# A change to a kernel

A Trainium2 kernel in raw Bass. Each change is traced through the code before it is run; then its result is given, and at the end why.

## The inputs

The reference program's inputs, by name, type and shape:

~~~text
x: float32 [2, 2048, 512]
itok_B_0_7: int32 [2]
condB_tauraws: float32 [2]
cond_256: float32 [2, 128]
condB_bn2: float32 [2]
cond_1024: float32 [2, 512]
L0_cond_weight: float32 [8, 512, 512]
L0_cond_bias: float32 [8, 512]
L1_cond_tau_ctx: float32 []
L1_cond_Wg: float32 [512, 1024]
L1_cond_bg: float32 [512]
L1_cond_Wn1: float32 [128, 512]
L1_cond_bn1: float32 [128]
L1_cond_Wsoma: float32 [512, 512]
L1_cond_bsoma: float32 [512]
L1_cond_Wtemp: float32 [512, 512]
L1_cond_btemp: float32 [512]
L1_cond_Wout: float32 [512, 512]
L1_cond_gamma: float32 [512]
L1_cond_beta: float32 [512]
~~~

## The kernel

This version passes the check below. Parts that the changes do not touch are left out, as marked.

~~~python
from contextlib import ExitStack
import concourse.bass as bass
from concourse import mybir
P = 128
E = 512
KT = E // P
N = 512
D = 2
BATCH = 2
SEQ = 2048
TPB = SEQ // N
TILES = BATCH * TPB
HI, LO = 0, 1
# ... lines 14 to 18 left out
CTX_ORDER = (2, 3, 0, 1)
# ... lines 20 to 23 left out
V_BG, V_BSOMA, V_BTEMP, V_BN1, V_BLEND = 0, 4, 8, 12, 13
V_COLS = 21
S_COLS = 1 + D
def build(nc, x_t, ids, w_subj, b_subj, w_g, w_n1, w_n2, w_soma, w_temp, w_out, vecs, scal, bn_2, gamma, beta, out):
    mod_dram = nc.dram_tensor("mod_rows", (D * N,), F32).ap()
    out_v = out.rearrange("b (t j p) e -> (b t) j p e", p=P, j=KT)
    with ExitStack() as ctx:
        def sb(name, shape, dt=F32):
            return ctx.enter_context(nc.sbuf_tensor(name, shape, dt))
        def sem(name):
            return ctx.enter_context(nc.semaphore(name))
        wl0 = sb("wl0", [P, KT, 2, E], F32R)
        wg = sb("wg", [P, 2 * KT, 2, E], F32R)
        wn1 = sb("wn1", [P, 1, 2, E], F32R)
        wn2 = sb("wn2", [P, 2, P], F32R)
        wsoma = sb("wsoma", [P, KT, 2, E], F32R)
# ... lines 40 to 42 left out
        ys = sb("ys", [P, KT, 2, N], F32R)
        cts = sb("cts", [P, KT + 2, 2, N], F32R)
        h1s = sb("h1s", [P, 2, N], F32R)
        xraw = sb("xraw", [P, KT, N])
        y = sb("y", [P, KT, N])
        soma = sb("soma", [P, KT, N])
        res = sb("res", [P, KT, E])
        th = sb("th", [P, 2, N])
        tr0 = sb("tr0", [P, 2, N])
        tr1 = sb("tr1", [P, N])
        h1 = sb("h1", [P, N])
        mod_row = sb("mod_row", [D, N])
# ... lines 55 to 59 left out
        vec = sb("vec", [P, V_COLS])
        half_b = sb("half_b", [P, V_BN1])
        bsubj = sb("bsubj", [P, BATCH, KT])
# ... lines 63 to 67 left out
        half_bn2 = sb("half_bn2", [D, 1])
# ... lines 69 to 73 left out
        blend = sb("blend", [P, D, KT])
# ... lines 75 to 77 left out
        tr_last = sb("tr_last", [P, D, KT])
# ... lines 79 to 82 left out
        idt = sb("idt", [1, BATCH], mybir.dt.int32)
        psA = ctx.enter_context(nc.psum_tensor("psA", [P, KT, N], F32))
        psB = ctx.enter_context(nc.psum_tensor("psB", [P, KT, N], F32))
        ids_in, small_in, bsubj_in, affine_in = (sem(f"{n}_in") for n in ("ids", "small", "bsubj", "affine"))
        x0_in = [sem(f"x0_in{c}") for c in range(KT)]
        x_in = sem("x_in")
        w1_in = sem("w1_in")
# ... lines 90 to 95 stand in the diff
        w1_hi, w1_lo = sem("w1_hi"), sem("w1_lo")
        n2_hi, n2_done = sem("n2_hi"), sem("n2_done")
        setup = sem("setup")
        mh_done = sem("mh_done")
        exp_ready, exp_done = sem("exp_ready"), sem("exp_done")
        xh, xl = sem("xh"), sem("xl")
# ... lines 102 to 108 stand in the diff
        mod_sent, mod_done = sem("mod_sent"), sem("mod_done")
        soma_done = sem("soma_done")
        g_th, gated = sem("g_th"), sem("gated")
        trace = sem("trace")
        blended, bl_hi, bl_lo = sem("blended"), sem("bl_hi"), sem("bl_lo")
        t_th, sg_raw, sg_hi, sg_lo = sem("t_th"), sem("sg_raw"), sem("sg_hi"), sem("sg_lo")
        turned, res_in, res_beta = sem("turned"), sem("res_in"), sem("res_beta")
        ln_stats, ln_mv, ln_centred, ln_eps, ln_rstd, result = (
            sem(f"ln_{n}") for n in ("stats", "mv", "centred", "eps", "rstd", "result"))
        def need(eng, semaphore, count):
            if not (isinstance(count, int) and count <= 0):
                eng.wait_ge(semaphore, count)
        def bits(ap):
            return ap.bitcast(F32)
        slices = ([("subj", k, wl0[:, k], 1.0) for k in range(KT)]
                  + [(w_n1, 0, wn1[:, 0], 1.0)]
                  + [(w_soma, k, wsoma[:, k], 1.0) for k in range(KT)]
                  + [(w_g, k, wg[:, k], 1.0) for k in range(2 * KT)]
                  + [(w_temp, k, wtemp[:, k], 1.0) for k in range(KT)]
                  + [(w_out, k, wout[:, k], 0.5) for k in range(KT)])
# ... lines 129 to 134 stand in the diff
        RES_DMAS = KT // PAIR * QUADS
        def tr_slot(c):
            return KT + c if c < 2 else c - 2
        @block.sync
        def _(sp):
            sp.dma_start(idt[:], ids).then_inc(ids_in, 16)
            def load_x0(c):
# ... lines 142 to 159 stand in the diff
                sp.wait_ge(xl, n * KT)
                sp.dma_start(xraw[:], x_t[bass.ds(n, 1)].rearrange("a p k t -> p (a k) t")).then_inc(x_in, 16)
            def store(n):
                for j in range(KT):
                    sp.wait_ge(result, n * KT + j + 1)
                    sp.dma_start(out_v[bass.ds(n, 1), j].rearrange("a p e -> p (a e)"), res[:, j]).then_inc(stored, 16)
            def spread_mod(n):
                need(sp, mod_two, n + 1)
                sp.dma_start(mod_dram.rearrange("(d n) -> d n", d=D), mod_row[:]).then_inc(mod_sent, 16)
                need(sp, mod_sent, (n + 1) * 16)
                need(sp, blended, n * KT)
                sp.dma_start(mod[:].rearrange("p d n -> p (d n)"), mod_dram.partition_broadcast(P)).then_inc(mod_done, 16)
            def residual(n):
                for i in range(KT // PAIR):
                    need(sp, turned, n * KT + (i + 1) * PAIR)
# ... lines 175 to 183 stand in the diff
                spread_mod(n + 1)
                residual(n + 1)
            sp.wait_ge(xl, 4 * KT)
            sp.dma_start(xraw[:], w_subj[bass.ds(sid[1], 1)].rearrange("s k p e -> p (s k) e")).then_inc(w1_in, 16)
            store(2)
            spread_mod(3)
            sp.wait_ge(w1_lo, KT)
            load_x(4)
            residual(3)
            load_x(5)
# ... lines 194 to 196 left out
            with sp.Fori(4, 6) as n:
                load_x(n + 2)
# ... lines 199 to 205 left out
            sp.wait_ge(stored, TILES * KT * 16)
        @block.tensor
        def _(pe):
            def split_mm(dst, w, a, start, stop):
                pe.matmul(dst, w[HI], a[HI], start=start, stop=False)
                pe.matmul(dst, w[HI], a[LO], start=False, stop=False)
                return pe.matmul(dst, w[LO], a[HI], start=False, stop=stop)
            def cols(w, k, o):
                return [w[:, k, h, o * P:(o + 1) * P] for h in (HI, LO)]
            def pair(a, k):
                return [a[:, k, h] for h in (HI, LO)]
            def weights(count):
                pe.wait_ge(w_lo, count)
            def first_subject_layer():
                for k in range(KT - 1):
                    pe.wait_ge(w_hi, AT_L0 + k + 1)
                    pe.wait_ge(xl, k + 1)
                    for o in range(KT):
                        pe.matmul(psB[:, o], cols(wl0, k, o)[HI], xs_sgs[:, k, HI], start=k == 0, stop=False)
                        pe.matmul(psB[:, o], cols(wl0, k, o)[HI], xs_sgs[:, k, LO], start=False, stop=False)
                    weights(AT_L0 + k + 1)
                    for o in range(KT):
                        pe.matmul(psB[:, o], cols(wl0, k, o)[LO], xs_sgs[:, k, HI], start=False, stop=False)
                weights(AT_L0 + KT)
                pe.wait_ge(xl, KT)
                for o in range(KT):
                    split_mm(psB[:, o], cols(wl0, KT - 1, o), pair(xs_sgs, KT - 1), False, True).then_inc(l0_mm, 1)
            def subject_layer(n):
                need(pe, soma_done, n * KT)
                for k in range(KT):
                    need(pe, xl, n * KT + k + 1)
                    for o in range(KT):
                        if k == 0 and o == 2:
                            need(pe, mod_th, n)
# ... lines 240 to 281 stand in the diff
                        weights(AT_TEMP + k + 1)
                    need(pe, bl_lo, n * KT + k + 1)
                    for o in range(KT):
                        if k == 0:
                            need(pe, g_th, n * KT + o + 1)
                        m = split_mm(psA[:, o], cols(wtemp, k, o), pair(cts, tr_slot(k)), k == 0, k == KT - 1)
                        if k == KT - 1:
                            m.then_inc(t_mm, 1)
            def output_layer(n, early):
                def with_high(k, j):
                    a = xs_sgs[:, k, HI, j * P:(j + 1) * P]
                    pe.matmul(psA[:, j], a, wout[:, k, HI], start=k == 0, stop=False)
                    pe.matmul(psA[:, j], a, wout[:, k, LO], start=False, stop=False)
                def with_low(k, j):
                    return pe.matmul(psA[:, j], xs_sgs[:, k, LO, j * P:(j + 1) * P], wout[:, k, HI],
                                     start=False, stop=k == KT - 1)
                for k, row_tiles in enumerate(early):
# ... lines 299 to 307 left out
                for j in range(KT):
                    for k in range(KT):
                        if k >= len(early) or j not in early[k]:
                            with_high(k, j)
# ... lines 312 to 318 stand in the diff
                    subject_layer(n + 1)
                temporal_layer(n, first)
                if not last:
                    hidden(n + 1)
                if first:
                    weights(END)
                output_layer(n, early=(range(KT), range(2) if last else range(KT)))
                if not last:
                    modulation(n + 1)
                    soma_layer(n + 1)
            pe.wait_ge(ident_done, 1)
            for _ in range(WARM_UPS):
# ... lines 331 to 340 stand in the diff
            step(3, boundary=True)
            with pe.Fori(4, TILES - 1) as n:
                step(n)
            step(TILES - 1, last=True)
        @block.scalar
        def _(act):
            act.dma_start(vec[:], vecs).then_inc(small_in, 16)
            act.dma_start(sca[:], scal.partition_broadcast(P)).then_inc(small_in, 16)
# ... lines 349 to 360 stand in the diff
                for c in range(KT):
                    act.activation(xs_sgs[:, c, HI], xraw[:, c], ACT.Copy).then_inc(xh, 1)
            def high_y0():
# ... lines 364 to 369 stand in the diff
                for o in range(KT):
                    need(act, l0_mm, n * KT + o + 1)
                    act.activation(y[:, o], psB[:, o], ACT.Identity, bias=bsubj[:, b, o:o + 1])
                    act.activation(ys[:, o, HI], psB[:, o], ACT.Identity, bias=bsubj[:, b, o:o + 1]).then_inc(y_hi, 1)
            def split_ctx(n, some):
                for i in some:
                    need(act, ctx_raw, n * KT + i + 1)
                    if i == 0:
                        need(act, g_mm, n * KT)
                    if i == 2:
# ... lines 380 to 401 stand in the diff
                    need(act, t_mm, n * KT)
# ... lines 403 to 408 stand in the diff
                    need(act, g_mm, n * KT + o + 1)
                    if o >= 2:
                        need(act, blended, n * KT + o - 1)
                    act.activation(th[:, o % 2], psA[:, o], ACT.Tanh, bias=half_b[:, V_BG + o:V_BG + o + 1], scale=0.5)\
                       .then_inc(g_th, 1)
                    if o >= 1:
                        split_blend(n, o - 1)
                    if o == 1 and late_x is not None:
                        split_x(late_x)
                split_blend(n, KT - 1)
            def temporal_gates(n):
                def gate(i):
                    need(act, t_mm, n * KT + i + 1)
                    if i < 2:
                        need(act, blended, n * KT + i + 3)
                    else:
                        need(act, res_in, (n + 1) * RES_DMAS * 16)
                    act.activation(gate_slots[i], psA[:, i], ACT.Tanh,
                                   bias=half_b[:, V_BTEMP + i:V_BTEMP + i + 1], scale=0.5).then_inc(t_th, 1)
                def high(i):
                    need(act, sg_raw, n * KT + i + 1)
                    act.activation(xs_sgs[:, i, HI], gate_slots[i], ACT.Copy).then_inc(sg_hi, 1)
                gate(0)
                gate(1)
                high(0)
                gate(2)
                gate(3)
# ... lines 436 to 441 stand in the diff
                        act.wait_ge(diag_done, KT + k + 1)
                        if k == 0:
                            need(act, l0_mm, n * KT + KT)
                        act.activation(wl0[:, k, HI], xraw[:, k], ACT.Copy).then_inc(w1_hi, 1)
                    gates(n, late_x=n + 1)
                else:
                    if not last:
                        split_x(n + 1)
                    gates(n)
                if not last:
                    make_y(n + 1, b_next)
                    split_ctx(n + 1, (0, 1))
                temporal_gates(n)
                if not last:
                    hidden(n + 1)
                    split_ctx(n + 1, (2, 3))
                    modulation(n + 1)
                    soma_act(n + 1)
            def high_x0(k):
                act.wait_ge(x0_in[k], 16)
                act.activation(xs_sgs[:, k, HI], xraw[:, k], ACT.Copy).then_inc(xh, 1)
            high_x0(0)
            for k in range(KT):
                split_weight(k)
                if k + 1 < KT:
                    high_x0(k + 1)
                if k == KT - 2:
                    act.wait_ge(exp_ready, 1)
                    act.activation(exps[:], sca[:], ACT.Exp).then_inc(exp_done, 1)
                    act.activation(bexp[:], bexp[:], ACT.Exp).then_inc(exp_done, 1)
                    act.activation(unused[:], sca[:, 0:1], ACT.Gelu)
            for i in range(AT_N1, AT_SOMA + 3):
                split_weight(i)
# ... lines 475 to 501 stand in the diff
            with act.Fori(4, TILES - 1) as n:
                step(n, 1)
            step(TILES - 1, 1, last=True)
        @block.gpsimd
        def _(pool):
            def add_beta(n):
                need(pool, sg_lo, n * KT + KT)
                need(pool, res_in, (n + 1) * RES_DMAS * 16)
                for j in range(KT):
                    pool.tensor_tensor(res[:, j], res[:, j], beta_b[:], ALU.add).then_inc(res_beta, 1)
            def inv_std(n):
                need(pool, result, n * KT)
                for j in range(KT):
                    need(pool, ln_mv, n * KT + j + 1)
                    pool.tensor_tensor(veps[:, j:j + 1], mv[:, j, 1:2], eps[:], ALU.add).then_inc(ln_eps, 1)
                    need(pool, ln_eps, n * KT + j + 1)
                    pool.tensor_tensor(rstd[:, j:j + 1], veps[:, j:j + 1], minus_half[:], ALU.pow).then_inc(ln_rstd, 1)
            pool.memset(ident[:], 0.0).then_inc(ident_zero, 1)
            pool.wait_ge(ident_zero, 1)
            pool.affine_select(out=ident[:], in_=ident[:], compare_op=ALU.not_equal, fill=1.0, base=0,
                               pattern=[[-1, P]], channel_multiplier=1).then_inc(ident_done, 1)
# ... lines 523 to 531 stand in the diff
                inv_std(n)
            step(0)
            with pool.Fori(1, TILES) as n:
                step(n)
        @block.vector
        def _(dve):
            def stt(dst, a, s, b, op0, op1):
                return dve.scalar_tensor_tensor(out=dst, in0=a, scalar=s, in1=b, op0=op0, op1=op1)
            def minus(dst, a, hi):
                return dve.tensor_tensor(dst, a, bits(hi), ALU.subtract)
            links = [0]
            const = sem("const")
# ... lines 544 to 547 left out
            def small_constants():
# ... lines 549 to 557 left out
                dve.tensor_scalar(half_bn2[:], bn2[:], 0.5, None, ALU.mult)
                dve.tensor_scalar(half_b[:], vec[:, 0:V_BN1], 0.5, None, ALU.mult).then_inc(setup, 1)
            def decays_and_blend():
                link(dve.tensor_copy(w2wide[:, 0:D], w2raw[:]))
                dve.tensor_copy(wn2[:, HI], w2wide[:]).then_inc(n2_hi, 1)
                dve.wait_ge(n2_hi, 1)
                minus(wn2[:, LO], w2wide[:], wn2[:, HI]).then_inc(n2_done, 1)
                dve.wait_ge(exp_done, 2)
                link(dve.tensor_scalar(exps[:], exps[:], 1.0, None, ALU.add))
                link(dve.reciprocal(decay[:], exps[:]))
                link(dve.tensor_tensor(bsum[:], bexp[:, 0], bexp[:, 1], ALU.add))
                link(dve.reciprocal(bsum[:], bsum[:]))
                for d in range(D):
                    link(stt(blend[:, d], bexp[:, d], 0.25, bsum[:], ALU.mult, ALU.mult))
            def add_identity(buf, k):
                block_k = buf[:, k * P:(k + 1) * P]
# ... lines 574 to 584 stand in the diff
                    minus(xs_sgs[:, c, LO], xraw[:, c], xs_sgs[:, c, HI]).then_inc(xl, 1)
            def y_low(n):
                for o in range(KT):
                    need(dve, y_hi, n * KT + o + 1)
                    minus(ys[:, o, LO], y[:, o], ys[:, o, HI]).then_inc(y_lo, 1)
            def low_y0():
                for o in range(KT):
                    dve.wait_ge(y_hi, o + 1)
                    stt(ys[:, o, LO], psB[:, o], bsubj[:, 0, o:o + 1], bits(ys[:, o, HI]), ALU.add, ALU.subtract)\
                        .then_inc(y_lo, 1)
            def context(n, some):
                if 0 in some:
                    need(dve, ctx_kept, n * KT)
                    need(dve, bl_lo, n * KT)
                else:
                    need(dve, ctx_lo, n * KT + 2)
                for i in some:
                    c = CTX_ORDER[i]
                    dve.tensor_tensor_scan(tr0[:, c % 2], decay[:, 0:1].to_broadcast([P, N]), y[:, c],
                                           ctx_last[:, c:c + 1], ALU.mult, ALU.add).then_inc(ctx_raw, 1)
                for i in some:
                    c = CTX_ORDER[i]
                    need(dve, ctx_raw, n * KT + i + 1)
                    dve.tensor_copy(ctx_last[:, c:c + 1], tr0[:, c % 2, N - 1:N]).then_inc(ctx_kept, 1)
                    need(dve, ctx_hi, n * KT + i + 1)
                    minus(cts[:, c, LO], tr0[:, c % 2], cts[:, c, HI]).then_inc(ctx_lo, 1)
            def hidden(n):
                need(dve, h1_hi, n + 1)
                minus(h1s[:, LO], h1[:], h1s[:, HI]).then_inc(h1_lo, 1)
            def modulation(n):
                need(dve, mod_th, n + 1)
                dve.tensor_scalar(mod_row[:], mod_row[:], 2.0, None, ALU.add).then_inc(mod_two, 1)
            def blend_low(n, c):
                need(dve, bl_hi, n * KT + c + 1)
                minus(cts[:, tr_slot(c), LO], tr0[:, c % 2], cts[:, tr_slot(c), HI]).then_inc(bl_lo, 1)
            def turn(n, i):
                if i == 0:
                    need(dve, stored, n * KT * 16)
                else:
                    need(dve, res_in, n * RES_DMAS * 16 + i * QUADS * 16)
                for j in range(PAIR):
# ... lines 626 to 632 stand in the diff
                need(dve, blended, n * KT)
                need(dve, ctx_lo, n * KT + KT)
                for c in range(KT):
                    s = c % 2
                    base = n * KT * STEPS + c * STEPS
                    need(dve, g_th, n * KT + c + 1)
                    if c >= 1:
                        need(dve, blended, n * KT + c)
                    stt(th[:, s], th[:, s], 1.0, y[:, c], ALU.add, ALU.mult).then_inc(gated, 1)
                    need(dve, gated, n * KT + c + 1)
                    if c >= 2:
                        need(dve, bl_lo, n * KT + c - 1)
                    stt(tr0[:, s], th[:, s], blend[:, 0, c:c + 1], mod[:, 0], ALU.mult, ALU.mult).then_inc(trace, 1)
                    stt(tr1[:], th[:, s], blend[:, 1, c:c + 1], mod[:, 1], ALU.mult, ALU.mult).then_inc(trace, 1)
                    if c >= 1:
                        blend_low(n, c - 1)
                    for d, buf in enumerate((tr0[:, s], tr1[:])):
                        dve.wait_ge(trace, base + d + 1)
                        dve.tensor_tensor_scan(buf, decay[:, 1 + d:2 + d].to_broadcast([P, N]), buf,
                                               tr_last[:, d, c:c + 1], ALU.mult, ALU.add).then_inc(trace, 1)
                    for d, buf in enumerate((tr0[:, s], tr1[:])):
                        dve.wait_ge(trace, base + D + d + 1)
                        dve.tensor_copy(tr_last[:, d, c:c + 1], buf[:, N - 1:N]).then_inc(trace, 1)
                    dve.wait_ge(trace, base + D + D + 1)
# ... lines 657 to 662 stand in the diff
            def soma_gate(n):
                need(dve, soma_done, n * KT + KT)
                for c in range(KT + 1):
                    if c < KT:
                        need(dve, t_th, n * KT + c + 1)
                        stt(gate_slots[c], gate_slots[c], 1.0, soma[:, c], ALU.add, ALU.mult).then_inc(sg_raw, 1)
                    if c >= 1:
                        need(dve, sg_hi, n * KT + c)
                        minus(xs_sgs[:, c - 1, LO], gate_slots[c - 1], xs_sgs[:, c - 1, HI]).then_inc(sg_lo, 1)
            def norm(n, last=False):
                def stats_of(j):
                    need(dve, o_mm, n * KT + j + 1)
                    dve.bn_stats(stats[:, j], psA[:, j]).then_inc(ln_stats, 1)
                def aggregate(j):
                    dve.bn_aggr(mv[:, j], stats[:, j]).then_inc(ln_mv, 1)
                def centre(j):
                    need(dve, ln_mv, n * KT + j + 1)
                    stt(normed[:, j % 2], psA[:, j], mv[:, j, 0:1], gamma_b[:], ALU.subtract, ALU.mult)\
                        .then_inc(ln_centred, 1)
# ... lines 682 to 717 left out
                finish(3)
            def second_weights_low():
                for k in range(KT):
                    dve.wait_ge(w1_hi, k + 1)
# ... lines 722 to 734 stand in the diff
                soma_gate(n)
                if not last:
                    hidden(n + 1)
                    context(n + 1, (2, 3))
                norm(n, last)
                if not last:
                    modulation(n + 1)
            dve.wait_ge(ident_done, 1)
            for k in range(KT):
                dve.wait_ge(stage_in[k], 16)
                add_identity(stage[k], k)
                x_low(0, (k,))
                split_weight(k)
                if k == 1:
                    small_constants()
            for i in range(AT_N1, AT_SOMA + 3):
                split_weight(i)
            dve.wait_ge(bsubj_in, 16 * BATCH)
            low_y0()
            split_weight(AT_SOMA + 3)
            split_weight(AT_G)
            decays_and_blend()
# ... lines 757 to 772 stand in the diff
            for k in range(KT):
                add_identity(xraw[:, k], k)
            step(3, boundary=True)
            dve.wait_ge(trace, TPB * KT * 6)
            link(dve.memset(tr_last[:], 0.0))
            with dve.Fori(4, TILES - 1) as n:
                step(n)
            step(TILES - 1, last=True)
def kernel(x, itok_B_0_7, condB_tauraws, cond_256, condB_bn2, cond_1024, L0_cond_weight, L0_cond_bias,
# ... lines 782 to 786 left out
    def tiled(a, axis):
        a = np.moveaxis(np.asarray(a), axis, -1)
        a = a.reshape(*a.shape[:-1], -1, QUADS, KT, QP).swapaxes(-3, -2).reshape(a.shape)
# ... lines 790 to 795 left out
    subj = tiled(tiled(L0_cond_weight, 1), 2)
    arrays = {
        "x_t": np.ascontiguousarray(tiled(x, 2).reshape(TILES, N, KT, P).transpose(0, 3, 2, 1)),
        "ids": np.asarray(itok_B_0_7).reshape(1, BATCH),
        "w_subj": np.ascontiguousarray(subj.transpose(0, 2, 1).reshape(subj.shape[0], KT, P, E)),
        "b_subj": np.ascontiguousarray(tiled(L0_cond_bias, 1).reshape(-1, KT, P).transpose(0, 2, 1)),
# ... lines 802 to 822 left out
~~~

## The check

Each version is built for the chip and then run in the instruction-level simulator with its race detector on. The run must end, and the outputs must be finite and agree with the reference within bounds. A version can fail by a data race, a semaphore race, a deadlock, NaN or inf, wrong values, a read of memory that it has not written, or a refusal by the build. The simulator fills memory that was never written with NaN and refuses most reads of bytes that still belong to an earlier tile. The race detector takes semaphore waits and drains, with what follows from them, as order. Queue order serves between TensorE's matmuls and transposes, except in the row-tile case below; on another engine it does not order a compute instruction's write after an earlier compute instruction's read, whatever the distance. It also counts as data races, when nothing orders them, two engines on one PSUM bank and 32-partition quadrant, reads included; two matmuls from different row tiles of one tiling mode into one bank and quadrant; and two Pool instructions in which different Q7 cores both read or both write the same 16 partitions, the cores being counted from each operand's start partition. A wait on an engine's compute instruction covers its earlier compute instructions. Most reads of SBUF or PSUM bytes last written under another tensor's name are refused, padding included.

## Change 1, to the kernel above

~~~diff
--- before.py
+++ after.py
@@ -90,6 +90,7 @@
         stored = sem("stored")
         SLOTS = 8
         stage_in = [sem(f"stage_in{s}") for s in range(SLOTS)]
+        late_in = [sem(f"late_in{k}") for k in range(KT)]
         ident_zero, ident_done = sem("ident_zero"), sem("ident_done")
         diag_done = sem("diag_done")
         w_hi, w_lo = sem("w_hi"), sem("w_lo")
@@ -102,7 +103,7 @@
         l0_mm, g_mm, t_mm, s_mm, o_mm = (sem(f"{n}_mm") for n in ("l0", "g", "t", "s", "o"))
         n1_mm, mod_mm = sem("n1_mm"), sem("mod_mm")
         y_hi, y_lo = sem("y_hi"), sem("y_lo")
-        y0_sum = sem("y0_sum")
+        y0_full = sem("y0_full")
         ctx_raw, ctx_hi, ctx_lo, ctx_kept = (sem(f"ctx_{n}") for n in ("raw", "hi", "lo", "kept"))
         h1_hi, h1_lo = sem("h1_hi"), sem("h1_lo")
         mod_th, mod_two = sem("mod_th"), sem("mod_two")
@@ -129,6 +130,13 @@
         AT_L0, AT_N1, AT_SOMA, AT_G, AT_TEMP, AT_OUT = 0, 4, 5, 9, 17, 21
         END = len(slices)
         stage = [res[:, 0], res[:, 1], res[:, 2], res[:, 3], th[:, 0], th[:, 1], normed[:, 0], normed[:, 1]]
+        def staged(i):
+            if i < AT_TEMP:
+                return stage[i % SLOTS], stage_in[i % SLOTS], 16 * (i // SLOTS + 1)
+            if i < AT_OUT:
+                s = (i - AT_TEMP + 1) % KT
+                return stage[s], stage_in[s], 64 if s == 0 else 48
+            return xraw[:, i - AT_OUT], late_in[i - AT_OUT], 16
         block = ctx.enter_context(nc.Block())
         gate_slots = [th[:, 0], th[:, 1], normed[:, 0], normed[:, 1]]
         turning = normed[:].rearrange("p i e -> p (i e)").rearrange("p (b i c) -> p b i c", b=P // QP, i=PAIR)
@@ -142,18 +150,30 @@
                 sp.dma_start(xraw[:, c], x_t[0, :, c]).then_inc(x0_in[c], 16)
             load_x0(0)
             sp.wait_ge(ids_in, 16)
-            sid = [sp.value_load(idt[0:1, b:b + 1], min_val=0, max_val=w_subj.shape[0] - 1) for b in range(BATCH)]
-            for i, (src, k, _, _) in enumerate(slices):
+            sid = [sp.value_load(idt[0:1, 0:1], min_val=0, max_val=w_subj.shape[0] - 1)]
+            def load_weight(i):
+                src, k, _, _ = slices[i]
+                rows_k = w_subj[bass.ds(sid[0], 1), k].rearrange("s p e -> p (s e)") if src == "subj" else src[k]
+                buf, landed, _ = staged(i)
+                sp.dma_start(buf, rows_k).then_inc(landed, 16)
+            for k in range(KT):
+                load_weight(k)
+                if k + 1 < KT:
+                    load_x0(k + 1)
+            load_weight(AT_N1)
+            sid.append(sp.value_load(idt[0:1, 1:2], min_val=0, max_val=w_subj.shape[0] - 1))
+            for b in range(BATCH):
+                sp.dma_start(bsubj[:, b], b_subj[bass.ds(sid[b], 1)].rearrange("s p k -> p (s k)"))\
+                  .then_inc(bsubj_in, 16)
+            for i in range(AT_SOMA, AT_TEMP):
                 if i >= SLOTS:
                     sp.wait_ge(w_lo, i - SLOTS + 1)
-                rows_k = w_subj[bass.ds(sid[0], 1), k].rearrange("s p e -> p (s e)") if src == "subj" else src[k]
-                sp.dma_start(stage[i % SLOTS], rows_k).then_inc(stage_in[i % SLOTS], 16)
-                if i + 1 < KT:
-                    load_x0(i + 1)
-                if i == AT_N1:
-                    for b in range(BATCH):
-                        sp.dma_start(bsubj[:, b], b_subj[bass.ds(sid[b], 1)].rearrange("s p k -> p (s k)"))\
-                          .then_inc(bsubj_in, 16)
+                load_weight(i)
+            sp.wait_ge(xl, KT)
+            sp.dma_start(xraw[:], x_t[1]).then_inc(x_in, 16)
+            for i in range(AT_TEMP, AT_OUT):
+                sp.wait_ge(w_lo, AT_TEMP if i == AT_OUT - 1 else i - SLOTS + 1)
+                load_weight(i)
             sp.dma_start(gamma_b[:], gamma.partition_broadcast(P)).then_inc(affine_in, 16)
             sp.dma_start(beta_b[:], beta.partition_broadcast(P)).then_inc(affine_in, 16)
             def load_x(n):
@@ -175,9 +195,12 @@
                     for q in range(QUADS):
                         sp.dma_start(res[:, i * PAIR:(i + 1) * PAIR, q * P:(q + 1) * P],
                                      turning[q * QP:(q + 1) * QP]).then_inc(res_in, 16)
-            load_x(1)
             spread_mod(0)
+            sp.wait_ge(xl, 2 * KT)
+            for i in range(AT_OUT, END):
+                load_weight(i)
             residual(0)
+            sp.wait_ge(w_lo, END)
             with sp.Fori(0, 2) as n:
                 load_x(n + 2)
                 store(n)
@@ -240,42 +263,63 @@
                         m = split_mm(psB[:, o], cols(wl0, k, o), pair(xs_sgs, k), k == 0, k == KT - 1)
                         if k == KT - 1:
                             m.then_inc(l0_mm, 1)
-            def hidden(n):
+            def hidden(n, bank=psB[:, 0]):
                 for k in range(KT):
                     need(pe, y_lo, n * KT + k + 1)
-                    m = split_mm(psB[:, 0], [wn1[:, 0, h, k * P:(k + 1) * P] for h in (HI, LO)], pair(ys, k),
+                    m = split_mm(bank, [wn1[:, 0, h, k * P:(k + 1) * P] for h in (HI, LO)], pair(ys, k),
                                  k == 0, k == KT - 1)
                 m.then_inc(n1_mm, 1)
-            def modulation(n):
+            def modulation(n, bank=psB[:, 2]):
                 need(pe, h1_lo, n + 1)
-                split_mm(psB[:, 2], [wn2[:, h] for h in (HI, LO)], [h1s[:, h] for h in (HI, LO)],
+                split_mm(bank, [wn2[:, h] for h in (HI, LO)], [h1s[:, h] for h in (HI, LO)],
                          True, True).then_inc(mod_mm, 1)
-            def soma_layer(n, first=False):
+            def soma_layer(n):
                 for o in range(KT):
                     if o == 1:
                         need(pe, h1_hi, n + 1)
                     if o >= 2:
                         need(pe, soma_done, n * KT + o - 1)
                     for k in range(KT):
-                        if first and o == 0:
-                            weights(AT_SOMA + k + 1)
                         m = split_mm(psB[:, 1 - o % 2], cols(wsoma, k, o), pair(ys, k), k == 0, k == KT - 1)
                     m.then_inc(s_mm, 1)
-            def gate_layer(n, first=False):
-                for o in range(KT):
+            def first_soma_layer():
+                for o in range(KT):
+                    pe.wait_ge(y0_full, o + 1)
+                    for k in range(KT):
+                        if o == 0:
+                            weights(AT_SOMA + k + 1)
+                        m = split_mm(psB[:, o], cols(wsoma, k, o), pair(ys, k), k == 0, k == KT - 1)
+                    m.then_inc(s_mm, 1)
+                    if o == 1:
+                        pe.wait_ge(n2_done, 1)
+                        modulation(0, psA[:, 2])
+            def gate_of_y(o):
+                for k in range(KT):
+                    split_mm(psA[:, o], cols(wg, k, o), pair(ys, k), k == 0, False)
+            def gate_of_ctx(n, o):
+                for i, k in enumerate(CTX_ORDER):
                     if o == 0:
-                        need(pe, ln_centred, n * KT)
-                    for k in range(KT):
-                        if first and o == 0:
-                            weights(AT_G + k + 1)
-                        split_mm(psA[:, o], cols(wg, k, o), pair(ys, k), k == 0, False)
-                    for i, k in enumerate(CTX_ORDER):
-                        if o == 0:
-                            need(pe, ctx_lo, n * KT + i + 1)
-                            if first:
-                                weights(AT_G + 2 * KT)
-                        m = split_mm(psA[:, o], cols(wg, KT + k, o), pair(cts, k), False, i == KT - 1)
-                    m.then_inc(g_mm, 1)
+                        need(pe, ctx_lo, n * KT + i + 1)
+                    m = split_mm(psA[:, o], cols(wg, KT + k, o), pair(cts, k), False, i == KT - 1)
+                m.then_inc(g_mm, 1)
+            def gate_layer(n):
+                need(pe, ln_centred, n * KT)
+                for o in range(KT):
+                    gate_of_y(o)
+                    gate_of_ctx(n, o)
+            def first_gate_layer():
+                weights(AT_G + KT)
+                gate_of_y(0)
+                gate_of_y(1)
+                weights(AT_G + 2 * KT)
+                gate_of_ctx(0, 0)
+                gate_of_ctx(0, 1)
+                pe.wait_ge(mod_th, 1)
+                gate_of_y(2)
+                gate_of_ctx(0, 2)
+                pe.wait_ge(h1_hi, 1)
+                gate_of_y(3)
+                gate_of_ctx(0, 3)
             def temporal_layer(n, first=False):
                 for k in range(KT):
                     if first:
@@ -312,7 +356,10 @@
                             m = with_low(k, j)
                     m.then_inc(o_mm, 1)
             def step(n, first=False, last=False, boundary=False):
-                gate_layer(n, first)
+                if first:
+                    first_gate_layer()
+                else:
+                    gate_layer(n)
                 if boundary:
                     pe.wait_ge(w1_lo, KT)
                 if not last:
@@ -331,10 +378,8 @@
                 pe.matmul(psA[:, 0, 0:P], ident[:], ident[:], start=True, stop=True)
             first_subject_layer()
             weights(AT_N1 + 1)
-            hidden(0)
-            soma_layer(0, first=True)
-            pe.wait_ge(n2_done, 1)
-            modulation(0)
+            hidden(0, psA[:, 3])
+            first_soma_layer()
             step(0, first=True)
             with pe.Fori(1, 3) as n:
                 step(n)
@@ -349,12 +394,13 @@
             act.dma_start(w2raw[:], w_n2).then_inc(small_in, 16)
             act.dma_start(bn2[:], bn_2).then_inc(small_in, 16)
             def split_weight(i):
+                buf, landed, count = staged(i)
                 if i < KT:
                     act.wait_ge(diag_done, i + 1)
                 else:
-                    act.wait_ge(stage_in[i % SLOTS], 16 * (i // SLOTS + 1))
+                    act.wait_ge(landed, count)
                 _, _, dst, scale = slices[i]
-                act.activation(dst[:, HI], stage[i % SLOTS], ACT.Copy, scale=scale).then_inc(w_hi, 1)
+                act.activation(dst[:, HI], buf, ACT.Copy, scale=scale).then_inc(w_hi, 1)
             def split_x(n):
                 need(act, x_in, n * 16)
                 need(act, o_mm, (n - 1) * KT)
@@ -364,6 +410,10 @@
                 for o in range(KT):
                     act.wait_ge(l0_mm, o + 1)
                     act.activation(ys[:, o, HI], psB[:, o], ACT.Identity, bias=bsubj[:, 0, o:o + 1]).then_inc(y_hi, 1)
+            def full_y0():
+                for o in range(KT):
+                    act.wait_ge(y_lo, o + 1)
+                    act.activation(y[:, o], psB[:, o], ACT.Identity, bias=bsubj[:, 0, o:o + 1]).then_inc(y0_full, 1)
             def make_y(n, b):
                 need(act, gated, n * KT)
                 need(act, turned, n * KT)
@@ -380,22 +430,26 @@
                         need(act, t_mm, n * KT)
                     c = CTX_ORDER[i]
                     act.activation(cts[:, c, HI], tr0[:, c % 2], ACT.Copy).then_inc(ctx_hi, 1)
-            def hidden(n):
+            def hidden(n, bank=psB[:, 0]):
                 need(act, n1_mm, n + 1)
                 need(act, h1_lo, n)
                 need(act, mod_mm, n)
-                act.activation(h1[:], psB[:, 0], ACT.Gelu, bias=vec[:, V_BN1:V_BN1 + 1])
-                act.activation(h1s[:, HI], psB[:, 0], ACT.Gelu, bias=vec[:, V_BN1:V_BN1 + 1]).then_inc(h1_hi, 1)
-            def modulation(n):
+                act.activation(h1[:], bank, ACT.Gelu, bias=vec[:, V_BN1:V_BN1 + 1])
+                act.activation(h1s[:, HI], bank, ACT.Gelu, bias=vec[:, V_BN1:V_BN1 + 1]).then_inc(h1_hi, 1)
+            def modulation(n, bank=psB[:, 2]):
                 need(act, mod_done, n * 16)
                 need(act, mod_mm, n + 1)
-                act.activation(mod_row[:], psB[0:D, 2], ACT.Tanh, bias=half_bn2[:], scale=0.5).then_inc(mod_th, 1)
-            def soma_act(n, some=range(KT)):
+                act.activation(mod_row[:], bank[0:D], ACT.Tanh, bias=half_bn2[:], scale=0.5).then_inc(mod_th, 1)
+            def soma_act(n):
                 need(act, sg_raw, n * KT)
-                for o in some:
+                for o in range(KT):
                     need(act, s_mm, n * KT + o + 1)
                     act.activation(soma[:, o], psB[:, 1 - o % 2], ACT.Gelu, bias=vec[:, V_BSOMA + o:V_BSOMA + o + 1])\
                        .then_inc(soma_done, 1)
+            def first_soma_act(o):
+                act.wait_ge(s_mm, o + 1)
+                act.activation(soma[:, o], psB[:, o], ACT.Gelu, bias=vec[:, V_BSOMA + o:V_BSOMA + o + 1])\
+                   .then_inc(soma_done, 1)
             def split_blend(n, c):
                 need(act, blended, n * KT + c + 1)
                 if c == 0:
@@ -403,6 +457,19 @@
                 if c == 2:
                     need(act, g_mm, n * KT + KT)
                 act.activation(cts[:, tr_slot(c), HI], tr0[:, c % 2], ACT.Copy).then_inc(bl_hi, 1)
+            def first_gates():
+                act.wait_ge(w_lo, AT_TEMP)
+                for o in range(KT):
+                    act.wait_ge(g_mm, o + 1)
+                    if o >= 2:
+                        act.wait_ge(blended, o - 1)
+                    act.activation(th[:, o % 2], psA[:, o], ACT.Tanh, bias=half_b[:, V_BG + o:V_BG + o + 1], scale=0.5)\
+                       .then_inc(g_th, 1)
+                    if o >= 1:
+                        split_blend(0, o - 1)
+                    if o >= 2:
+                        split_weight(AT_OUT + 2 * (o - 2))
+                        split_weight(AT_OUT + 2 * (o - 2) + 1)
             def gates(n, late_x=None):
                 need(act, sg_lo, n * KT)
                 for o in range(KT):
@@ -436,6 +503,16 @@
                 high(1)
                 high(2)
                 high(3)
+            def first_step():
+                first_gates()
+                make_y(1, 0)
+                split_blend(0, KT - 1)
+                temporal_gates(0)
+                hidden(1)
+                split_ctx(1, (0, 1))
+                split_ctx(1, (2, 3))
+                modulation(1)
+                soma_act(1)
             def step(n, b_next, last=False, boundary=False):
                 if boundary:
                     for k in range(KT):
@@ -475,27 +552,28 @@
             act.wait_ge(bsubj_in, 16 * BATCH)
             high_y0()
             split_weight(AT_SOMA + 3)
+            full_y0()
             split_weight(AT_G)
-            hidden(0)
+            hidden(0, psA[:, 3])
             for i in (1, 2):
                 split_weight(AT_G + i)
-            soma_act(0, (0,))
+            first_soma_act(0)
             for i in (3, 4):
                 split_weight(AT_G + i)
-            soma_act(0, (1,))
+            first_soma_act(1)
+            split_weight(AT_G + 5)
             split_ctx(0, (0, 1))
-            split_weight(AT_G + 5)
-            soma_act(0, (2,))
+            act.wait_ge(setup, 1)
+            modulation(0, psA[:, 2])
             split_weight(AT_G + 6)
-            soma_act(0, (3,))
+            first_soma_act(2)
             split_weight(AT_G + 7)
-            act.wait_ge(setup, 1)
-            modulation(0)
+            first_soma_act(3)
             split_ctx(0, (2, 3))
-            for i in range(AT_TEMP, END):
+            split_x(1)
+            for i in range(AT_TEMP, AT_OUT):
                 split_weight(i)
-            act.wait_ge(w_lo, END)
-            step(0, 0)
+            first_step()
             with act.Fori(1, 3) as n:
                 step(n, 0)
             step(3, 1, boundary=True)
@@ -523,9 +601,6 @@
             pool.memset(eps[:], EPS)
             pool.memset(minus_half[:], -0.5).then_inc(mh_done, 1)
             pool.wait_ge(mh_done, 1)
-            for o in range(KT):
-                pool.wait_ge(y_lo, o + 1)
-                pool.tensor_tensor(y[:, o], bits(ys[:, o, HI]), bits(ys[:, o, LO]), ALU.add).then_inc(y0_sum, 1)
             pool.wait_ge(affine_in, 32)
             def step(n):
                 add_beta(n)
@@ -574,11 +649,12 @@
                 dve.tensor_tensor(block_k, block_k, ident[:], ALU.add).then_inc(diag_done, 1)
             def split_weight(i):
                 _, _, dst, scale = slices[i]
+                buf, _, _ = staged(i)
                 dve.wait_ge(w_hi, i + 1)
                 if scale == 1.0:
-                    minus(dst[:, LO], stage[i % SLOTS], dst[:, HI]).then_inc(w_lo, 1)
+                    minus(dst[:, LO], buf, dst[:, HI]).then_inc(w_lo, 1)
                 else:
-                    stt(dst[:, LO], stage[i % SLOTS], scale, bits(dst[:, HI]), ALU.mult, ALU.subtract).then_inc(w_lo, 1)
+                    stt(dst[:, LO], buf, scale, bits(dst[:, HI]), ALU.mult, ALU.subtract).then_inc(w_lo, 1)
             def x_low(n, some=range(KT)):
                 for c in some:
                     need(dve, xh, n * KT + c + 1)
@@ -626,7 +702,7 @@
                     rows_j = y[:, :, (i * PAIR + j) * P:(i * PAIR + j + 1) * P]
                     dve.transpose(turning[:, :, j].rearrange("p b (k f) -> p b k f", k=KT),
                                   rows_j.rearrange("p k (t b) -> p b k t", b=P // QP)).then_inc(turned, 1)
-            def traces(n, boundary=False):
+            def traces(n, first=False, boundary=False):
                 STEPS = 6
                 need(dve, mod_done, (n + 1) * 16)
                 need(dve, trace, n * KT * STEPS)
@@ -657,6 +733,8 @@
                     dve.tensor_tensor(tr0[:, s], tr0[:, s], tr1[:], ALU.add).then_inc(blended, 1)
                     if boundary and c == 1:
                         x_low(n + 1)
+                    if first and c == 0:
+                        turn(n, 0)
                     if c == 1:
                         turn(n, 1)
                 blend_low(n, KT - 1)
@@ -722,13 +800,24 @@
                     minus(wl0[:, k, LO], xraw[:, k], wl0[:, k, HI]).then_inc(w1_lo, 1)
                 dve.wait_ge(ctx_kept, TPB * KT)
                 link(dve.memset(ctx_last[:], 0.0))
+            def first_step():
+                traces(0, first=True)
+                y_low(1)
+                for i in range(AT_OUT, END):
+                    split_weight(i)
+                soma_gate(0)
+                hidden(1)
+                context(1, (0, 1))
+                context(1, (2, 3))
+                norm(0)
+                modulation(1)
             def step(n, last=False, boundary=False):
                 if boundary:
                     second_weights_low()
                 elif not last:
                     x_low(n + 1)
                 turn(n, 0)
-                traces(n, boundary)
+                traces(n, boundary=boundary)
                 if not last:
                     y_low(n + 1)
                     context(n + 1, (0, 1))
@@ -757,16 +846,17 @@
             hidden(0)
             for i in range(1, 5):
                 split_weight(AT_G + i)
-            dve.wait_ge(y0_sum, KT)
+            dve.wait_ge(y0_full, KT)
             context(0, (0, 1))
-            for i in range(5, 8):
+            split_weight(AT_G + 5)
+            modulation(0)
+            for i in range(6, 8):
                 split_weight(AT_G + i)
-            modulation(0)
             context(0, (2, 3))
-            for i in range(AT_TEMP, END):
+            x_low(1)
+            for i in range(AT_TEMP, AT_OUT):
                 split_weight(i)
-            dve.wait_ge(w_lo, END)
-            step(0)
+            first_step()
             with dve.Fori(1, 3) as n:
                 step(n)
             dve.wait_ge(w1_in, 16)
~~~

### Trace

1. Hunks in order.
- `late_in[0..3]` is new and `y0_sum` becomes `y0_full`. `staged(i)` maps weights 17..20 to `res` slots and 21..24 to `xraw`.
- Sync: the load order changes, `sid[1]` is read later, tile 1 of x goes to `xraw` early, and wout goes there after `xl` 8.
- Tensor: hidden(0) uses `psA[:, 3]`, modulation(0) uses `psA[:, 2]`, the first soma uses `psB[:, o]`, and the first gate layer is reordered.
- Scalar: `full_y0`, `first_soma_act`, `first_gates` and `first_step` are added; `split_x(1)` moves early.
- Pool: its y sum is removed.
- Vector: `turn(0, 0)` moves inside `traces`, wout splits follow `y_low(1)`, context(1) moves later, and `wait_ge(w_lo, END)` goes.

2. Slot counts. Weights 0..16 use slot i % 8. Slot 0 takes 0, 8, 16, so 48; slots 1..3 take two each, so 32. Weight 17 gives s = 1, 18 gives 2, 19 gives 3, all expecting 48; 20 gives s = 0 and expects 64. The overwrite waits are `w_lo` 10, 11, 12 and 17. The previous occupants are 9, 10, 11 and 16, whose low splits raise `w_lo` to exactly those values. Each low split waited for `w_hi`, so both readers are finished, and no two loads on one semaphore are in flight together.

3. `xraw` reuse. `sp.wait_ge(xl, KT)` precedes x_t[1]; each `xl` follows the `xh` of that slice, so both engines' reads are over. `x_in` becomes 16, as `split_x(1)` expects. Wout waits for `xl` 8, the end of `x_low(1)`. `load_x(2)` follows `sp.wait_ge(w_lo, END)`, so it cannot overwrite a wout slice being split. `late_in[k]` counts 16 once.

4. Does the early `split_x(1)` overwrite `xs_sgs` still being multiplied? `high_y0` already waited for `l0_mm` 4 on Scalar. The Vector write of LO comes after `xh` 5 and inherits that. The old HI read by Vector is behind `xl` 4, through SP and `x_in`. The later sgs writes stand behind `make_y(1, 0)`, which waits `l0_mm` 8.

5. Banks of psB. Bank o is read by Scalar (`y_hi`), then Vector (waits `y_hi`), then Scalar (`full_y0` waits `y_lo` o+1), then written by `first_soma_layer` after `y0_full` o+1. `first_soma_act` waits `s_mm` o+1, and `subject_layer(1)` waits `soma_done` 4. No two engines meet in one of these banks.

6. Banks of psA. Hidden(0) fills bank 3, read by two Gelus, the second raising `h1_hi`; `gate_of_y(3)` waits `h1_hi` 1. Modulation(0) fills bank 2, and `gate_of_y(2)` waits `mod_th` 1. Banks 0 and 1 saw only warm-up matmuls from the same queue. Each bank's y group starts with start=True at k 0, and the context products follow in the same bank, so accumulation holds. `bank[0:D]` is a start-0 partition slice, legal for Scalar.

7. The removed Vector wait on `w_lo` END: who now orders Vector writes after its own stage reads? `th` was stage 4 and 5, last weights 12 and 13. Scalar executes `act.wait_ge(w_lo, AT_TEMP)` before writing `th`, and Vector's in-place write follows `g_th`. `turning` is `normed`, last weights 14 and 15. `traces` waits `mod_done` 16; that DMA was issued by SP after its wait for `w_lo` 17 at weight 20. So the transposes are ordered after those reads. `residual(0)` writes `res` after `turned` 2, a Vector instruction later than all temp splits, so `w_lo` 21 is covered.

8. y of tile 0. Scalar now writes it with `ACT.Identity` plus the same bias, first writer of `y`. `dve.wait_ge(y0_full, KT)` precedes the first scan. `make_y(1)` waits `gated` 4 and `turned` 4 before rewriting y. Its write to `ys` is behind `g_mm` 4 from `first_gates`, and the soma products precede those matmuls in the queue.

9. Boot progress. Scalar: split 8, full_y0, split 9, hidden, 10, 11, soma 0, 12, 13, soma 1, 14, ctx(0,1), modulation, 15, soma 2, 16, soma 3, ctx(2,3), split_x(1), 17..20. Vector: low_y0, 8, 9, decays (`n2_done`), hidden, 10..13, context(0,1), 14, modulation, 15, 16, context(2,3), x_low(1), 17..20. Tensor emits `s_mm` 2 before waiting `n2_done` and `h1_lo`, both free by then. Scalar's split 14 needs only a load freed by `w_lo` 7, so Vector inside context(0,1) gets its `ctx_hi`. Nothing circular appears.

10. First step. SP: mod_two 1, mod_done 16, `xl` 8, four wout loads, residual. Vector c=0 blends and turns two; c=1 blends 2 and then waits `res_in` for the first pair, which SP sends. Scalar at o=2 needs `blended` 1, at o=3 `blended` 2; its wout splits need `late_in`, already issued. Vector c=3 needs `bl_lo` 2, from splits done at o=2, and `blend_low` 2 needs `bl_hi` 3, raised at o=3. Only `blend_low` 3 needs the split after `make_y(1, 0)`. That needs `l0_mm` 8, and `subject_layer(1)` needs `soma_done` 4, `xl` 8 and `mod_th` 1, all met. Temporal matmuls then get `bl_lo` 4.

11. Remainder of tile 0. Vector `y_low(1)` then wout splits bring `w_lo` to 25 before Tensor's `weights(END)`. Soma_gate(0) pairs with temporal_gates(0), whose gate(2) waits all of `res_in`. Both engines then do hidden(1), context 0,1, context 2,3. Split_ctx(1) waits `g_mm` 4 and `t_mm` 4 before rewriting `cts`; Vector's `tr0` rewrite waits `bl_lo` 4. Tensor's hidden(1) writes psB 0 after `y_lo` 5, which follows Scalar's reads.

12. Smaller points. Removing Pool's sum leaves `affine_in`; `add_beta(0)` is ordered by `sg_lo` 4 and `res_in`. How `gamma_b` is ordered for Vector is left open; no removed wait concerned `affine_in`. The constants' initialisation is also partly left out, and `setup` is still waited before `modulation(0)` and the gates. Steps 1 onward start with the same counter totals: `xh` 8, `x_in` 16, `y_hi` 8, `turned` 4, `s_mm` 8.

13. Weighing. No race, cycle or miscount was found. The riskiest new access is the Vector transpose into `normed` without the old `w_lo` wait; `need(dve, mod_done, (n + 1) * 16)`, behind SP's wait for `w_lo` 17, closes it. The forecast is a pass, with the residual doubt in the left-out lines.

Verdict before the run: it passes the check (chance of passing: 86 in 100).

### Result

The version passed the check. It also gave the right result on a Trainium2 chip.

## Why change 1 passed

A near version failed with a data race:

~~~text
PsumBankConflict: PSUM bank conflict (core 0): Activation READ(psB) and the earlier DVE READ(psB) both use PSUM bank 4, partitions 0-31, and nothing orders them: the earlier instruction is DVE instruction #25 and engine Activation is only synchronized with DVE instructions through #20.
[cut]
~~~

From that version to this one:

~~~diff
--- before.py
+++ after.py
@@ -413,4 +413,5 @@
             def full_y0():
                 for o in range(KT):
+                    act.wait_ge(y_lo, o + 1)
                     act.activation(y[:, o], psB[:, o], ACT.Identity, bias=bsubj[:, 0, o:o + 1]).then_inc(y0_full, 1)
             def make_y(n, b):
@@ -507,7 +508,7 @@
                 make_y(1, 0)
                 split_blend(0, KT - 1)
-                split_ctx(1, (0, 1))
                 temporal_gates(0)
                 hidden(1)
+                split_ctx(1, (0, 1))
                 split_ctx(1, (2, 3))
                 modulation(1)
~~~

The easiest place to break is the new `full_y0`. Before the change, Pool summed the halves in `ys` after `y_lo` and touched no PSUM. Now Scalar reads `psB[:, o]` again, while Vector's `low_y0` reads the same bank for `ys[:, o, LO]`. `act.wait_ge(y_lo, o + 1)` keeps them apart: that count comes from the very Vector instruction that reads bank o, so Scalar's read starts after it ends. `y0_full` then passes the order on to Tensor, which overwrites bank o in `first_soma_layer`.

The near version lacks that wait. It also places `split_ctx(1, (0, 1))` before `temporal_gates(0)`. That is a separate fault, which the message does not report: Scalar would wait there for `ctx_raw` 5, which Vector raises only after `soma_gate(0)`, and that waits for `t_th` from `temporal_gates(0)`, a circular wait. The message names Activation READ(psB) against the earlier DVE READ(psB), DVE #25, on bank 4, with Activation synchronized with DVE only through #20. In the printed code only `low_y0` reads psB on Vector, and the added wait orders `full_y0` behind it. Bank 4 is likely `psB[:, 0]`, psA taking the four banks before it, which would make o = 0.

The deciding rule, that reads against reads count when two engines share a bank and 32-partition quadrant, is in the check and the message. The Trainium skill's PSUM page says the same of the chip: ScalarE read with VectorE read raised the collision on 20 of 20 executes, mostly with wrong data. The near version on a chip is not run.

The trace in hindsight. The forecast was right. Step 5 decided it: it orders bank o as Scalar's `y_hi` read, Vector's read, then "`full_y0` waits `y_lo` o+1", the line the near version lacks. Step 13 ranks the `normed` transpose as riskiest instead; the near run shows the psB re-read was a real risk, though step 5 had closed it.

Step 6 is false in "Banks 0 and 1 saw only warm-up matmuls": the warm-ups write `psA[:, 0, 0:P]`, so bank 1 saw none before `gate_of_y(1)`. Its conclusion stands.

Steps 7 and 10 use a PAIR of 2, whose definition is left out. Step 12 left open the order of `gamma_b` and some constants; the pass settles that for the simulator, and the chip run gave the right result.

To carry over. When a sum of SBUF halves is replaced by a second read of the PSUM bank, check that the new read is ordered against every other engine's read of that bank and 32-partition quadrant, not only after the write.
